# A change to a kernel

A Trainium2 kernel in Tile for eight cores. Each change is traced through the code before it is run; then its result is given, and at the end why.

## The inputs

From the reference program:

~~~python
kernel_name = 'mk_decoder_postln_d1_seqx_r4_506d6e'
~~~

The reference program's inputs, by name, type and shape, before any split over the cores:

~~~text
x: bfloat16 [32, 128, 256]
ctx_1024: bfloat16 [32, 128, 256]
L0_attn_W_xproj: bfloat16 [96, 256]
L0_attn_W_dt: bfloat16 [256, 64]
L0_attn_b_dt: bfloat16 [256]
L0_attn_A_log: bfloat16 [256, 16]
L0_xattn_Wq: bfloat16 [256, 256]
L0_xattn_Wk: bfloat16 [256, 256]
L0_xattn_Wv: bfloat16 [256, 256]
L0_xattn_Wo: bfloat16 [256, 256]
L0_xattn_ln_gamma: bfloat16 [256]
L0_xattn_ln_beta: bfloat16 [256]
L0_ffn_Wg: bfloat16 [256, 8]
L0_ffn_W1: bfloat16 [8, 256, 1024]
L0_ffn_b1: bfloat16 [8, 1024]
L0_ffn_W2: bfloat16 [8, 1024, 256]
L0_ffn_b2: bfloat16 [8, 256]
~~~

## The kernel

This version passes the check below.

~~~python
import contextlib
import itertools
import concourse.bass as bass
import concourse.tile as tile
from concourse import mybir
BF = mybir.dt.bfloat16
F32 = mybir.dt.float32
ALU = mybir.AluOpType
ACT = mybir.ActivationFunctionType
AX = mybir.AxisListType
ALL = ("core_a", "core_b", "hbm")
GROUPS = [list(range(8))]
P = 128
NB = 4
D = 256
NS = 16
NH = 16
NE = 8
FF = 1024
KTOP = 1024
EPS = 1e-5
def input_shard_spec():
    return {
        "x": (ALL, None, None),
        "ctx_1024": (ALL, None, None),
    }
def kernel(tc: tile.TileContext, ins: dict, outs: list) -> None:
    nc = tc.nc
    with contextlib.ExitStack() as st:
        build(tc, nc, ins, outs[0], st)
def build(tc, nc, ins, out, st):
    ET = mybir.EngineType
    pid = nc.sync.partition_id()
    pid_v = nc.vector.partition_id()
    pid_g = nc.gpsimd.partition_id()
    cp = st.enter_context(tc.sbuf_pool(name="const", bufs=1))
    wp = st.enter_context(tc.sbuf_pool(name="work", bufs=2))
    sp = st.enter_context(tc.sbuf_pool(name="small", bufs=4))
    dp = st.enter_context(tc.tile_pool(name="dram", bufs=1, space=bass.MemoryType.DRAM))
    ps = st.enter_context(tc.psum_pool(name="ps", bufs=2))
    man = contextlib.ExitStack()
    man.enter_context(tc.manual_schedule(engines={ET.PE, ET.Activation, ET.DVE, ET.Pool, ET.SP}))
    def psum_dbx():
        return ps.tile([P, 512], F32, name="dbx", tag="big", bufs=6)
    def psum_y():
        return ps.tile([P, 256], F32, name="yacc", tag="yacc", bufs=1)
    def psum_big():
        return ps.tile([P, 512], F32, name="big", tag="big", bufs=6)
    def psum_sm(shape, dt=F32):
        return ps.tile(shape, dt, name="sm", tag="sm", bufs=1)
    ones = cp.tile([P, P], BF, name="ones")
    nc.vector.memset(ones[:], 1.0)
    ident = cp.tile([P, P], BF, name="ident")
    nc.gpsimd.affine_select(
        out=ident[:], in_=ones[:], compare_op=ALU.is_equal, fill=0.0, base=0, pattern=[[-1, P]], channel_multiplier=1
    )
    def transpose(dst, src, n):
        nc.tensor.transpose(dst, src, ident[0:n, 0:n])
    warm = ps.tile([P, P], F32, name="warm", tag="yacc", bufs=1)
    for _ in range(28):
        nc.tensor.matmul(warm[:], ones[:], ones[:], start=True, stop=True)
    x_g = [cp.tile([P, 2, D], BF, name=f"x_sb{g}") for g in range(2)]
    x_sb = [x_g[b // 2][:, b % 2] for b in range(NB)]
    xr = ins["x"][:].rearrange("b t d -> t b d")
    wx_n = cp.tile([96, D], BF, name="wx_n")
    nc.scalar.dma_start(out=wx_n[:], in_=ins["L0_attn_W_xproj"][:])
    nc.sync.dma_start(out=x_g[0][:], in_=xr[:, 0:2])
    wdt_n = cp.tile([P, 2, 64], BF, name="wdt_n")
    nc.scalar.dma_start(out=wdt_n[:], in_=ins["L0_attn_W_dt"][:].rearrange("(k p) r -> p k r", p=P))
    alog = cp.tile([P, 2, NS], BF, name="alog")
    nc.sync.dma_start(out=alog[:], in_=ins["L0_attn_A_log"][:].rearrange("(k p) n -> p k n", p=P))
    vec_n = cp.tile([6, P], BF, name="vec_n")
    nc.scalar.dma_start(out=vec_n[0:2, :], in_=ins["L0_attn_b_dt"][:].rearrange("(k p) -> k p", p=P))
    nc.scalar.dma_start(out=vec_n[2:4, :], in_=ins["L0_xattn_ln_gamma"][:].rearrange("(k p) -> k p", p=P))
    nc.scalar.dma_start(out=vec_n[4:6, :], in_=ins["L0_xattn_ln_beta"][:].rearrange("(k p) -> k p", p=P))
    nc.sync.dma_start(out=x_g[1][:], in_=xr[:, 2:4])
    c_sb = cp.tile([P, NB, D], BF, name="c_sb")
    nc.sync.dma_start(out=c_sb[:], in_=ins["ctx_1024"][:].rearrange("b t d -> t b d"))
    w_n = {}
    for nm in ("Wk", "Wv", "Wq", "Wo"):
        w_n[nm] = cp.tile([P, 2, D], BF, name="n_" + nm)
    def load_w(nm):
        nc.sync.dma_start(out=w_n[nm][:], in_=ins["L0_xattn_" + nm][:].rearrange("(k p) d -> p k d", p=P))
    negA = cp.tile([P, 2, NS], F32, name="negA")
    nc.scalar.activation(negA[:], alog[:], ACT.Exp)
    wxT = cp.tile([P, 2, 96], BF, name="wxT")
    t = psum_sm([P, 2, 96], BF)
    for k in range(2):
        transpose(t[:, k], wx_n[:, k * P : (k + 1) * P], 96)
    nc.vector.tensor_copy(wxT[:], t[:])
    xT = cp.tile([P, 2, NB, P], BF, name="xT")
    for g in range(2):
        t = psum_big()[:].bitcast(BF).rearrange("p (k b l) -> p k b l", k=4, b=2)[:, 0:2]
        for bb in range(2):
            for k in range(2):
                transpose(t[:, k, bb], x_sb[2 * g + bb][:, k * P : (k + 1) * P], P)
        nc.vector.tensor_copy(xT[:, :, 2 * g : 2 * g + 2], t)
    wdtT = cp.tile([64, 2, P], BF, name="wdtT")
    t = psum_sm([64, 2, P], BF)
    for k in range(2):
        transpose(t[:, k], wdt_n[:, k, :], P)
    nc.vector.tensor_copy(wdtT[:], t[:])
    vT_ps = psum_sm([P, 6], BF)
    transpose(vT_ps[:], vec_n[:], 6)
    vT = cp.tile([P, 6], F32, name="vT")
    nc.vector.tensor_copy(vT[:], vT_ps[:])
    xTf = xT[:].rearrange("p k b l -> p k (b l)")
    dtl = cp.tile([64, NB * P], BF, name="dtl")
    pl = psum_big()
    for k in range(2):
        nc.tensor.matmul(pl[0:64, :], wxT[:, k, 0:64], xTf[:, k, :], start=(k == 0), stop=(k == 1))
    nc.vector.tensor_copy(dtl[:], pl[0:64, :])
    pz = [psum_dbx(), psum_dbx()]
    delta_t = [cp.tile([P, NB, P], BF, name=f"delta{dt}") for dt in range(2)]
    delta = [[delta_t[dt][:, 2 * g : 2 * g + 2] for dt in range(2)] for g in range(2)]
    for dt in range(2):
        nc.tensor.matmul(pz[dt][:], wdtT[:, dt, :], dtl[:], start=True, stop=True)
        nc.scalar.activation(
            delta_t[dt][:].rearrange("p b l -> p (b l)"), pz[dt][:], ACT.Softplus, bias=vT[:, dt : dt + 1]
        )
    nc.scalar.preload_act_table_set("natural_log_exp_and_others")
    def act_e(*args, **kw):
        return nc.scalar.activation(*args, **kw).ins
    pb = psum_sm([P, NB, NS])
    for b in range(NB):
        for k in range(2):
            nc.tensor.matmul(pb[:, b, :], xT[:, k, b], wxT[:, k, 64:80], start=(k == 0), stop=(k == 1))
    b_tok = cp.tile([P, NB, NS], BF, name="b_tok")
    nc.vector.tensor_copy(b_tok[:], pb[:])
    pc = psum_big()
    for k in range(2):
        nc.tensor.matmul(pc[0:16, :], wxT[:, k, 80:96], xTf[:, k, :], start=(k == 0), stop=(k == 1))
    cT = cp.tile([16, NB, P], BF, name="cT")
    nc.vector.tensor_copy(cT[:].rearrange("n b l -> n (b l)"), pc[0:16, :])
    u = [cp.tile([P, D], BF, name=f"u{b}") for b in range(NB)]
    c_dram = dp.tile([NB, NS, P], BF, name="c_dram")
    bdiag = [[None] * 4 for _ in range(NB)]
    def make_u(b):
        t = psum_sm([P, D], BF)
        for dt in range(2):
            transpose(t[:, dt * P : (dt + 1) * P], delta[b // 2][dt][:, b % 2, :], P)
        nc.vector.tensor_tensor(u[b][:], t[:], x_sb[b], ALU.mult)
    def make_bdiag(b, c, eng):
        bd = wp.tile([P, 4, P], BF, name="bdiag", tag="bdiag", bufs=8)
        bsrc = b_tok[:, b, c * 4 : c * 4 + 4].unsqueeze(2).to_broadcast([P, 4, P])
        if eng is nc.gpsimd:
            nc.gpsimd.affine_select(
                out=bd[:], in_=bsrc, compare_op=ALU.is_equal, fill=0.0, base=0, pattern=[[0, 4], [-1, P]], channel_multiplier=1
            )
        else:
            eng.tensor_tensor(bd[:], ident[:].unsqueeze(1).to_broadcast([P, 4, P]), bsrc, ALU.mult)
        bdiag[b][c] = bd
    a_t = {}
    def make_a_tile(g, dt, c):
        a = cp.tile([P, 2, 4, P], BF, name="a", tag=f"a{dt}{c}")
        nc.gpsimd.memset(a[:, :, :, 0:1], 0.0)
        a_t[g, dt, c] = a
    def exp_a(g, dt, n):
        act_e(
            a_t[g, dt, n // 4][:, :, n % 4, 1:P],
            delta[g][dt][:, :, 1:P],
            ACT.Exp,
            scale=negA[:, dt, n : n + 1],
        )
    for dt in range(2):
        for c in range(4):
            make_a_tile(0, dt, c)
    nc.vector.tensor_scalar(negA[:], negA[:], -1.0, None, ALU.mult)
    make_u(0)
    make_bdiag(0, 0, nc.vector)
    for c in range(1, 4):
        make_bdiag(0, c, nc.gpsimd)
    for n in range(4):
        exp_a(0, 0, n)
    for b in range(1, NB):
        make_u(b)
    c_bc = []
    def load_cbc(b):
        cb = cp.tile([P, NS * P], BF, name="c_bc", tag="cbc", bufs=2)
        nc.sync.dma_start(
            out=cb[:], in_=c_dram[b].rearrange("n l -> (n l)").unsqueeze(0).to_broadcast([P, NS * P])
        )
        c_bc.append(cb)
    nc.sync.dma_start(out=c_dram[:].rearrange("b n l -> n b l"), in_=cT[:])
    load_w("Wk")
    load_cbc(0)
    load_w("Wv")
    load_w("Wq")
    load_cbc(1)
    load_w("Wo")
    wg = cp.tile([P, 2, NE], BF, name="wg")
    nc.sync.dma_start(out=wg[:], in_=ins["L0_ffn_Wg"][:].rearrange("(k p) e -> p k e", p=P))
    wgc = cp.tile([P, 2, 1], BF, name="wgc")
    nc.sync.dma_start(
        out=wgc[:], in_=ins["L0_ffn_Wg"][:].rearrange("(k p) e -> p k e", p=P)[:, :, bass.ds(pid, 1)]
    )
    b1_n = cp.tile([64, P], BF, name="b1_n")
    nc.sync.dma_start(out=b1_n[:], in_=ins["L0_ffn_b1"][:].rearrange("e (f p) -> (e f) p", p=P))
    b2_sb = cp.tile([NE, D], BF, name="b2_sb")
    nc.sync.dma_start(out=b2_sb[:], in_=ins["L0_ffn_b2"][:])
    w1a = cp.tile([P, NE, 2, FF], BF, name="w1a")
    w2a = cp.tile([P, NE, 8, D], BF, name="w2a")
    w1 = [w1a[:, e] for e in range(NE)]
    w2 = [w2a[:, e] for e in range(NE)]
    for e in range(NE):
        nc.sync.dma_start(out=w1[e], in_=ins["L0_ffn_W1"][e].rearrange("(k p) f -> p k f", p=P))
        nc.sync.dma_start(out=w2[e], in_=ins["L0_ffn_W2"][e].rearrange("(k p) d -> p k d", p=P))
        if e == 3:
            load_cbc(2)
    load_cbc(3)
    hm = cp.tile([P, 8], BF, name="hm")
    nc.gpsimd.affine_select(
        out=hm[:], in_=ones[:, 0:8], compare_op=ALU.is_ge, fill=0.0, base=0, pattern=[[-16, 8]], channel_multiplier=1
    )
    nc.gpsimd.affine_select(
        out=hm[:], in_=hm[:], compare_op=ALU.is_ge, fill=0.0, base=15, pattern=[[16, 8]], channel_multiplier=-1
    )
    qsc = cp.tile([P, 4], F32, name="qsc")
    nc.gpsimd.tensor_scalar(qsc[:], vT[:, 2:6], 0.25, None, ALU.mult)
    iota_p = cp.tile([P, 1], F32, name="iota_p")
    nc.gpsimd.iota(iota_p[:], pattern=[[0, 1]], base=0, channel_multiplier=1, allow_small_or_imprecise_dtypes=True)
    nhalf = cp.tile([P, 1], F32, name="nhalf")
    nc.gpsimd.memset(nhalf[:], -0.5)
    eps_t = cp.tile([P, 1], F32, name="eps_t")
    nc.gpsimd.memset(eps_t[:], EPS)
    last_exp = [None]
    def ln_stats(src, late=False):
        stt = sp.tile([P, 6], F32, name="bnst")
        nc.vector.bn_stats(stt[:], src)
        mv = sp.tile([P, 2], F32, name="bnmv")
        nc.vector.bn_aggr(mv[:], stt[:])
        rs = sp.tile([P, 2], F32, name="rstd")
        if late:
            nc.gpsimd.tensor_scalar(rs[:, 1:2], mv[:, 1:2], EPS, None, ALU.add)
            nc.gpsimd.tensor_tensor(rs[:, 0:1], rs[:, 1:2], nhalf[:], ALU.pow)
        else:
            act_e(rs[:, 1:2], mv[:, 1:2], ACT.Ln, bias=eps_t[:])
            last_exp[0] = act_e(rs[:, 0:1], rs[:, 1:2], ACT.Exp, scale=-0.5)
        return mv, rs
    def ln_nmr(mr):
        mv, rs = mr
        nm = sp.tile([P, 2], F32, name="nm")
        nc.scalar.activation(nm[:, 1:2], mv[:, 0:1], ACT.Copy, scale=-1.0)
        nc.scalar.activation(nm[:, 0:1], nm[:, 1:2], ACT.Copy, scale=rs[:, 0:1])
        return nm
    def ln_apply_act(dst, src, mr, nm):
        nc.scalar.activation(dst, src, ACT.Identity, scale=mr[1][:, 0:1], bias=nm[:, 0:1])
    def ln_apply(dst, src, mr):
        mv, rs = mr
        nc.vector.tensor_scalar(dst, src, mv[:, 0:1], rs[:, 0:1], ALU.subtract, ALU.mult)
    wT = {}
    def make_wT(nm):
        wT[nm] = cp.tile([P, 2, D], BF, name="T_" + nm)
        t = psum_big()[:].bitcast(BF).rearrange("p (k d) -> p k d", k=4)[:, 0:2]
        for ki in range(2):
            for ko in range(2):
                transpose(t[:, ki, ko * P : (ko + 1) * P], w_n[nm][:, ko, ki * P : (ki + 1) * P], P)
        nc.vector.tensor_copy(wT[nm][:], t)
    kmask = {}
    v_aug = {}
    def kv(b):
        t = psum_sm([P, 2, P], BF)
        for k in range(2):
            transpose(t[:, k], c_sb[:, b, k * P : (k + 1) * P], P)
        cTb = wp.tile([P, 2, P], BF, name="cTb")
        nc.scalar.copy(cTb[:], t[:])
        yield
        pk = psum_big()
        for k in range(2):
            nc.tensor.matmul(pk[:, 0:D], cTb[:, k], wT["Wk"][:, k], start=(k == 0), stop=(k == 1))
        for k in range(2):
            nc.tensor.matmul(pk[:, D : 2 * D], cTb[:, k], wT["Wv"][:, k], start=(k == 0), stop=(k == 1))
        yield
        mr = ln_stats(pk[:, 0:D], late=(b == 3))
        nm = ln_nmr(mr) if b == 2 else None
        va = cp.tile([P, NH, 17], BF, name=f"vaug{b}")
        nc.gpsimd.memset(va[:, :, 16:17], 1.0)
        vcopy = nc.vector.tensor_copy if b < 2 else nc.scalar.copy
        vcopy(va[:, :, 0:16], pk[:, D : 2 * D].rearrange("p (h d) -> p h d", h=NH))
        v_aug[b] = va
        yield
        kn = wp.tile([P, D], BF, name="kn")
        if b == 2:
            ln_apply_act(kn[:], pk[:, 0:D], mr, nm)
        else:
            ln_apply(kn[:], pk[:, 0:D], mr)
        t = psum_sm([P, 2, P], BF)
        for k in range(2):
            transpose(t[:, k], kn[:, k * P : (k + 1) * P], P)
        kT = wp.tile([P, 2, P], BF, name="kT", bufs=2)
        if b < 2:
            yield
        for k in range(2):
            if b < 2:
                nc.vector.tensor_scalar(
                    kT[:, k], t[:, k], vT[:, 2 + k : 3 + k], vT[:, 4 + k : 5 + k], ALU.mult, ALU.add
                )
            else:
                nc.scalar.activation(
                    kT[:, k], t[:, k], ACT.Identity, scale=vT[:, 2 + k : 3 + k], bias=vT[:, 4 + k : 5 + k]
                )
        if b >= 2:
            yield
        km = cp.tile([P, 2, 8, P], BF, name="kmask", bufs=2)
        kmask[b] = km
        def mask_part(k, q):
            nc.gpsimd.tensor_tensor(
                km[:, k, q * 4 : q * 4 + 4],
                kT[:, k].unsqueeze(1).to_broadcast([P, 4, P]),
                hm[:, q * 4 : q * 4 + 4].unsqueeze(2).to_broadcast([P, 4, P]),
                ALU.mult,
            )
        mask_part(0, 0)
        mask_part(0, 1)
        yield
        mask_part(1, 0)
        mask_part(1, 1)
        yield
    negm = []
    for i in range(2):
        nm_t = cp.tile([P, P], BF, name=f"negm{i}")
        nc.gpsimd.memset(nm_t[:], 0.0)
        negm.append(nm_t)
    x2m12 = cp.tile([P, 2, D], BF, name="x2m12")
    x2m0 = cp.tile([P, D], BF, name="x2m0")
    x2m3 = cp.tile([P, D], BF, name="x2m3")
    x2m = [x2m0[:], x2m12[:, 0], x2m12[:, 1], x2m3[:]]
    xm = [cp.tile([P, 2, P], BF, name=f"xm{b}") for b in range(NB)]
    x2T = [cp.tile([P, 2, P], BF, name=f"x2T{b}") for b in range(NB)]
    pys = {}
    pd = {}
    def dbx(j):
        b, dt, ng = j // 8, (j % 8) // 4, j % 4
        pd[j] = psum_dbx()
        nc.tensor.matmul(
            pd[j][:],
            u[b][:, dt * P : (dt + 1) * P],
            bdiag[b][ng][:].rearrange("p n l -> p (n l)"),
            start=True,
            stop=True,
        )
    hcs = {}
    def ymm(b, q):
        dt, g2 = q // 2, q % 2
        if q == 0:
            pys[b] = psum_y()
            nc.tensor.matmul(pys[b][:], ident[:], x_sb[b], start=True, stop=True)
        for n in range(8):
            nc.tensor.matmul(
                pys[b][:, dt * P : (dt + 1) * P],
                hcs[b, q][:, n * P : (n + 1) * P],
                ident[:],
                start=False,
                stop=(g2 == 1 and n == 7),
                skip_group_check=True,
            )
    POOL_HC = {(b, q) for b in range(3) for q in (0, 1, 2)} | {(3, 0)}
    def stage1(b):
        for q in range(4):
            dt, g2 = q // 2, q % 2
            h = wp.tile([P, 8 * P], BF, name="h", bufs=2)
            for g in range(2):
                j = b * 8 + q * 2 + g
                nc.vector.tensor_tensor_scan(
                    h[:, g * 512 : (g + 1) * 512],
                    a_t[b // 2, dt, g2 * 2 + g][:, b % 2].rearrange("p n l -> p (n l)"),
                    pd[j][:],
                    0.0,
                    ALU.mult,
                    ALU.add,
                )
                if 0 < j < 30:
                    dbx(j + 2)
                if g == 0:
                    hc = wp.tile([P, 8 * P], BF, name="hc", bufs=3)
                    hcs[b, q] = hc
                    if q >= 2:
                        ymm(b, q - 2)
                sl = slice(g * 512, (g + 1) * 512)
                if (b, q) in POOL_HC:
                    nc.gpsimd.tensor_tensor(
                        hc[:, sl], h[:, sl], c_bc[b][:, g2 * 1024 + g * 512 : g2 * 1024 + (g + 1) * 512], ALU.mult
                    )
                elif g == 1:
                    nc.vector.tensor_tensor(hc[:], h[:], c_bc[b][:, g2 * 1024 : (g2 + 1) * 1024], ALU.mult)
                yield
        ymm(b, 2)
        ymm(b, 3)
        yield
    def attention(b):
        cpy = nc.vector.tensor_copy if b == 3 else nc.scalar.copy
        x1 = wp.tile([P, D], BF, name="x1")
        mr = ln_stats(pys[b][:], late=(b == 2))
        nm = ln_nmr(mr) if b == 1 else None
        yield
        if b == 1:
            ln_apply_act(x1[:], pys[b][:], mr, nm)
        else:
            ln_apply(x1[:], pys[b][:], mr)
        t = psum_sm([P, 2, P], BF)
        for k in range(2):
            transpose(t[:, k], x1[:, k * P : (k + 1) * P], P)
        x1T = wp.tile([P, 2, P], BF, name="x1T")
        cpy(x1T[:], t[:])
        pq = psum_big()[:, 0:D]
        for k in range(2):
            nc.tensor.matmul(pq, x1T[:, k], wT["Wq"][:, k], start=(k == 0), stop=(k == 1))
        yield
        mr = ln_stats(pq, late=(b >= 2))
        nm = ln_nmr(mr) if b == 1 else None
        yield
        qn = wp.tile([P, D], BF, name="qn")
        if b == 1:
            ln_apply_act(qn[:], pq, mr, nm)
        else:
            ln_apply(qn[:], pq, mr)
        t = psum_sm([P, 2, P], BF)
        for k in range(2):
            transpose(t[:, k], qn[:, k * P : (k + 1) * P], P)
        qT = wp.tile([P, 2, P], BF, name="qT")
        for k in range(2):
            if b == 3:
                nc.vector.tensor_scalar(
                    qT[:, k], t[:, k], qsc[:, k : k + 1], qsc[:, 2 + k : 3 + k], ALU.mult, ALU.add
                )
            else:
                nc.scalar.activation(
                    qT[:, k], t[:, k], ACT.Identity, scale=qsc[:, k : k + 1], bias=qsc[:, 2 + k : 3 + k]
                )
        mx = sp.tile([P, NH], F32, name="mx")
        def smax(c):
            s_ps = psum_big()
            nc.tensor.matmul(
                s_ps[:],
                qT[:, c // 2],
                kmask[b][:, c // 2, (c % 2) * 4 : (c % 2) * 4 + 4, :].rearrange("p h k -> p (h k)"),
                start=True,
                stop=True,
            )
            return s_ps
        def smax2(c, s_ps):
            nc.vector.tensor_reduce(
                mx[:, c * 4 : (c + 1) * 4], s_ps[:].rearrange("p (h k) -> p h k", h=4), AX.X, ALU.max
            )
        if b < 3:
            yield
        s0 = smax(0)
        s1 = smax(1)
        yield
        smax2(0, s0)
        s2 = smax(2)
        smax2(1, s1)
        s3 = smax(3)
        yield
        smax2(2, s2)
        smax2(3, s3)
        ngm = negm[b % 2]
        nc.vector.tensor_scalar(ngm[:, 0:NH], mx[:], -1.0, None, ALU.mult)
        t = psum_sm([P, P], BF)
        transpose(t[:], ngm[:], P)
        mT = wp.tile([P, P], BF, name="mT")
        cpy(mT[:], t[:])
        ats_ = {}
        def st_exp(c):
            st_ps = psum_big()
            for hh in range(4):
                h = c * 4 + hh
                o = st_ps[:, hh * P : (hh + 1) * P]
                nc.tensor.matmul(o, kmask[b][:, c // 2, h % 8, :], qT[:, c // 2], start=True, stop=False)
                nc.tensor.matmul(o, ident[:, h : h + 1].to_broadcast([P, P]), mT[:], start=False, stop=True)
            at = wp.tile([P, 512], BF, name="at", bufs=2)
            act_e(at[:], st_ps[:], ACT.Exp)
            ats_[c] = at
        yield
        st_exp(0)
        st_exp(1)
        yield
        pctx = psum_big()[:, 0 : NH * 17].rearrange("p (h d) -> p h d", h=NH)
        def ctx(c):
            for hh in range(4):
                h = c * 4 + hh
                nc.tensor.matmul(
                    pctx[:, h, :], ats_[c][:, hh * P : (hh + 1) * P], v_aug[b][:, h, :], start=True, stop=True
                )
        if b == 3:
            st_exp(2)
            st_exp(3)
            ctx(0)
            ctx(1)
        else:
            ctx(0)
            st_exp(2)
            ctx(1)
            st_exp(3)
        yield
        ctx(2)
        ctx(3)
        yield
        rc = sp.tile([P, NH, 1], F32, name="rc")
        nc.vector.reciprocal(rc[:], pctx[:, :, 16:17])
        cn = wp.tile([P, NH, 16], BF, name="cn")
        nc.vector.tensor_tensor(cn[:], pctx[:, :, 0:16], rc[:].to_broadcast([P, NH, 16]), ALU.mult)
        t = psum_sm([P, 2, P], BF)
        cnf = cn[:].rearrange("p h d -> p (h d)")
        for k in range(2):
            transpose(t[:, k], cnf[:, k * P : (k + 1) * P], P)
        cnT = wp.tile([P, 2, P], BF, name="cnT")
        cpy(cnT[:], t[:])
        po = psum_big()[:, 0:D]
        nc.tensor.matmul(po, ident[:], x1[:], start=True, stop=False)
        for k in range(2):
            nc.tensor.matmul(po, cnT[:, k], wT["Wo"][:, k], start=False, stop=(k == 1))
        yield
        mr = ln_stats(po, late=(b >= 1))
        nm = ln_nmr(mr) if b == 1 else None
        yield
        x2 = wp.tile([P, D], BF, name="x2")
        if b == 1:
            ln_apply_act(x2[:], po, mr, nm)
        else:
            ln_apply(x2[:], po, mr)
        t = psum_sm([P, 2, P], BF)
        for k in range(2):
            transpose(t[:, k], x2[:, k * P : (k + 1) * P], P)
        cpy(x2T[b][:], t[:])
        gather_x2(b)
        yield
    wgr = cp.tile([P, 2, P], BF, name="wgr")
    rng = cp.tile([P, 1], F32, name="rng")
    b1T = cp.tile([P, 64], F32, name="b1T")
    phalf = cp.tile([P, 1], F32, name="phalf")
    nc.gpsimd.memset(phalf[:], 0.5)
    NR = 3
    steps = [cp.tile([P, 1], F32, name=f"step{r}") for r in range(NR)]
    lom = [cp.tile([P, 1], F32, name=f"lom{r}") for r in range(NR)]
    tpre = [cp.tile([P, 1], F32, name=f"tpre{r}") for r in range(NR)]
    tp = [cp.tile([P, 1], F32, name=f"tp{r}") for r in range(NR)]
    lo = [cp.tile([P, 1], F32, name=f"lo{r}") for r in range(NR + 1)]
    def setup():
        nc.gpsimd.tensor_copy(wgr[:], wgc[:].to_broadcast([P, 2, P]))
        yield
        pn = psum_sm([P, 65])
        for k in range(2):
            nc.tensor.matmul(pn[:, 0:1], wgr[:, k], wgc[:, k], start=(k == 0), stop=(k == 1))
        nc.scalar.activation(rng[:], pn[:, 0:1], ACT.Copy, bias=1e-20)
        nc.gpsimd.tensor_tensor(rng[:], rng[:], phalf[:], ALU.pow)
        for r in range(NR):
            nc.gpsimd.tensor_scalar(steps[r][:], rng[:], R2 / (128.0 ** (r + 1)), None, ALU.mult)
        nc.gpsimd.tensor_scalar(lo[0][:], rng[:], -R2 / 2, None, ALU.mult)
        nc.gpsimd.tensor_tensor(tp[0][:], iota_p[:], steps[0][:], ALU.mult)
        nc.gpsimd.tensor_tensor(tp[0][:], tp[0][:], lo[0][:], ALU.add)
        yield
        t = psum_sm([P, 64], BF)
        transpose(t[:], b1_n[:], 64)
        nc.scalar.copy(b1T[:], t[:])
        yield
    R2 = 32.0 * 1.02
    s01 = cp.tile([P, 2, 2, 512], F32, name="s01", tag="s01")
    s_all = [s01[:, 0], s01[:, 1]] + [cp.tile([P, 2, 512], F32, name=f"s_all{b}")[:] for b in (2, 3)]
    s_loc = [cp.tile([P, NE], F32, name=f"s_loc{b}") for b in range(NB)]
    ev = {}
    junk = cp.tile([P, 1024], mybir.dt.uint8, name="junk")
    junk2 = cp.tile([P, 1024], BF, name="junk2", tag="junk2")
    cnt0 = cp.tile([P, 5], F32, name="cnt0")
    def gather_x2(b):
        ev[b] = wp.tile([P, 8, 2 * P], BF, name="ev", tag="ev", bufs=2)
        with tc.collective(replica_groups=GROUPS, shared_outs=[ev[b][:]], sems=1) as cc:
            inc = cc.remote_dma_broadcast_einops(
                ev[b][:],
                x2T[b][:].rearrange("p k t -> p (k t)"),
                remote_sem=cc.sems[0],
                repeat="R p f -> S p R f",
            )
            cc.wait_inc(cc.sems[0], inc, acquire=[ev[b][:]], expected_ns=3500)
    def logits(b, count=False):
        for half in range(2):
            pr = psum_big()
            for k in range(2):
                nc.tensor.matmul(
                    pr[:].rearrange("p (r t) -> p r t", r=4),
                    wgr[:, k],
                    ev[b][:, half * 4 : (half + 1) * 4, k * P : (k + 1) * P],
                    start=(k == 0),
                    stop=(k == 1),
                )
            nc.scalar.copy(s_all[b][:, half], pr[:])
            if count:
                nc.vector.tensor_scalar(
                    junk[:, 0:512], pr[:], tp[0][:, 0:1], 0.0, ALU.is_ge, ALU.add, accum_out=cnt0[:, 3 + half : 4 + half]
                )
    def mix(b):
        for k in range(2):
            eng, pd_ = (nc.gpsimd, pid_g) if b == 0 else (nc.vector, pid_v)
            eng.tensor_copy(
                xm[b][:, k].rearrange("p (r t) -> p r t", r=8), ev[b][:, :, bass.ds(pd_ * 16 + k * P, 16)]
            )
        yield
        if b == 3:
            t = psum_big()[:].bitcast(BF).rearrange("p (k t) -> p k t", k=8)[:, 0:2]
        else:
            t = psum_sm([P, 2, P], BF)[:]
        for k in range(2):
            transpose(t[:, k], xm[b][:, k], P)
        nc.scalar.copy(x2m[b], t.rearrange("p k t -> p (k t)"))
        pl = psum_big()[:, 0:NE] if b == 3 else psum_sm([P, NE])[:]
        for k in range(2):
            nc.tensor.matmul(pl, xm[b][:, k], wg[:, k], start=(k == 0), stop=(k == 1))
        nc.scalar.copy(s_loc[b][:], pl)
        yield
    o_sb = {}
    def make_o(b):
        o = cp.tile([P, NE, D], BF, name=f"o{b}")
        o_sb[b] = [o[:, e] for e in range(NE)]
    def ffn_single(b):
        make_o(b)
        prev = None
        pend = []
        def flush():
            while pend:
                dst, po = pend.pop()
                nc.scalar.copy(dst, po[:, 0:D])
        def l1(e, hf, hid):
            ph = psum_dbx()
            for f4 in range(4):
                f = hf * 4 + f4
                for k in range(2):
                    nc.tensor.matmul(
                        ph[:, f4 * P : (f4 + 1) * P],
                        w1[e][:, k, f * P : (f + 1) * P],
                        xm[b][:, k],
                        start=(k == 0),
                        stop=(k == 1),
                    )
            for f4 in range(4):
                f = hf * 4 + f4
                nc.scalar.activation(
                    hid[:, f], ph[:, f4 * P : (f4 + 1) * P], ACT.Gelu, bias=b1T[:, e * 8 + f : e * 8 + f + 1]
                )
        def l2(e, hid, po, hf):
            for f in range(hf * 4, hf * 4 + 4):
                nc.tensor.matmul(po[:, 0:D], hid[:, f], w2[e][:, f], start=(f == 0), stop=(f == 7))
            if hf == 1:
                pend.append((o_sb[b][e], po))
        for e in range(NE + 1):
            if e < NE:
                hid = wp.tile([P, 8, P], BF, name="hid", bufs=2)
                l1(e, 0, hid)
                flush()
                yield
            if prev is not None:
                po = psum_dbx()
                l2(*prev, po, 0)
                yield
            if e < NE:
                l1(e, 1, hid)
                yield
            if prev is not None:
                l2(*prev, po, 1)
                yield
            prev = (e, hid)
        flush()
        yield
    thr = cp.tile([P, NE, 1], F32, name="thr")
    def count(dst, b, r):
        nc.vector.tensor_scalar(
            junk[:],
            s_all[b].rearrange("p h t -> p (h t)"),
            tp[r][:, 0:1],
            0.0,
            ALU.is_ge,
            ALU.add,
            accum_out=dst,
        )
    def thr_pre(r):
        nc.vector.tensor_tensor(lom[r][:], lo[r][:], steps[r][:], ALU.subtract)
        if r + 1 < NR:
            nc.vector.scalar_tensor_tensor(tpre[r][:], iota_p[:], steps[r + 1][:, 0:1], lom[r][:], ALU.mult, ALU.add)
    def thr_counts(r):
        cd = cp.tile([P, 2], F32, name=f"cd{r}")
        sg = cp.tile([P, 2], F32, name=f"sg{r}")
        for i, b in enumerate((2, 3)):
            nc.scalar.activation(
                junk2[:],
                s_all[b].rearrange("p h t -> p (h t)"),
                ACT.Sign,
                scale=-1.0,
                bias=tp[r][:],
                accum_out=sg[:, i : i + 1],
            )
        for i in range(2):
            count(cd[:, i : i + 1], i, r)
        thr_pre(r)
        return cd, sg
    def thr_end(r, cnts):
        cs = cp.tile([P, 1], F32, name=f"cs{r}")
        ind = cp.tile([P, 1], BF, name=f"ind{r}")
        if r == 0:
            nc.vector.tensor_reduce(cs[:], cnt0[:], AX.X, ALU.add)
            nc.vector.tensor_scalar(ind[:], cs[:], float(KTOP) - 0.5, None, ALU.is_ge)
        else:
            cd, sg = cnts
            c2 = cp.tile([P, 2], F32, name=f"cc{r}")
            nc.vector.scalar_tensor_tensor(c2[:], sg[:], -0.5, cd[:], ALU.mult, ALU.add, accum_out=cs[:])
            nc.vector.tensor_scalar(ind[:], cs[:], float(KTOP) - 0.5 - 1024.0, None, ALU.is_ge)
        pj = psum_sm([P, 1])
        nc.tensor.matmul(pj[:], ones[:], ind[:], start=True, stop=True)
        if r + 1 < NR:
            nc.vector.scalar_tensor_tensor(
                tp[r + 1][:], pj[:], steps[r][:, 0:1], tpre[r][:], ALU.mult, ALU.add
            )
        nc.vector.scalar_tensor_tensor(lo[r + 1][:], pj[:], steps[r][:, 0:1], lom[r][:], ALU.mult, ALU.add)
    gm = cp.tile([P, NB, NE], F32, name="gm")
    gmb = cp.tile([P, NB, NE], BF, name="gmb")
    gt = cp.tile([P, NB, NE], F32, name="gt")
    msk = cp.tile([P, NB, NE], F32, name="msk")
    def thresholds():
        with tc.collective(replica_groups=GROUPS, shared_outs=[thr[:]], sems=1) as cc:
            inc = cc.remote_dma_broadcast_einops(
                thr[:], lo[NR][:], remote_sem=cc.sems[0], repeat="R p f -> S p R f"
            )
            cc.wait_inc(cc.sems[0], inc, acquire=[thr[:]], expected_ns=600)
    def gate_vals(b):
        nc.scalar.activation(gt[:, b], s_loc[b][:], ACT.Tanh, scale=0.5)
        nc.vector.tensor_scalar(gt[:, b], gt[:, b], 0.5, 0.5, ALU.mult, ALU.add)
    def gates():
        for b in (1, 2, 3, 0):
            nc.vector.tensor_tensor(msk[:, b], s_loc[b][:], thr[:].rearrange("p e o -> p (e o)"), ALU.is_ge)
        nc.vector.tensor_tensor(gm[:], gt[:], msk[:], ALU.mult)
        nc.vector.tensor_copy(gmb[:], gm[:])
    NSP = 3
    upper = cp.tile([P, P], BF, name="upper")
    nc.gpsimd.affine_select(
        out=upper[:], in_=ones[:], compare_op=ALU.is_ge, fill=0.0, base=0, pattern=[[1, P]], channel_multiplier=-1
    )
    iota_s = cp.tile([P, P], BF, name="iota_s")
    nc.gpsimd.iota(
        iota_s[:], pattern=[[1, P]], base=1, channel_multiplier=0, allow_small_or_imprecise_dtypes=True
    )
    posm = cp.tile([P, NSP, NE], F32, name="posm")
    cnt_i = cp.tile([1, 1], mybir.dt.int32, name="cnt_i")
    def ranks():
        mskb = cp.tile([P, NB, NE], BF, name="mskb")
        nc.vector.tensor_copy(mskb[:], msk[:])
        pr = psum_sm([P, 4, NE])
        nc.tensor.matmul(pr[:, 0:3], upper[:], mskb[:, 1:4], start=True, stop=True)
        nc.tensor.matmul(
            pr[:, 1:3], ones[:], mskb[:, 1:2].to_broadcast([P, 2, NE]), start=False, stop=True, skip_group_check=True
        )
        nc.tensor.matmul(pr[:, 2:3], ones[:], mskb[:, 2:3], start=False, stop=True, skip_group_check=True)
        nc.vector.tensor_tensor(posm[:], pr[:, 0:3], msk[:, 1:4], ALU.mult)
        pc = psum_sm([P, NE])
        for b in range(1, 4):
            nc.tensor.matmul(pc[:], ones[:], mskb[:, b], start=(b == 1), stop=(b == 3))
        cm = cp.tile([P, 1], F32, name="cm")
        nc.vector.tensor_reduce(cm[:], pc[:], AX.X, ALU.max)
        nc.vector.tensor_copy(cnt_i[:], cm[0:1, :])
    accs = []
    gmT = cp.tile([NE, NB, P], BF, name="gmT")
    def acc_start():
        a12 = psum_dbx()
        a3 = psum_y()
        accs.extend([a12[:, 0:D], a12[:, D : 2 * D], a3[:]])
        nc.tensor.matmul(a12[:], ident[:], x2m12[:].rearrange("p b d -> p (b d)"), start=True, stop=True)
        nc.tensor.matmul(a3[:], ident[:], x2m3[:], start=True, stop=True)
        t = psum_sm([NE, NB, P], BF)
        for b in range(NB):
            transpose(t[:, b], gmb[:, b], P)
        nc.vector.tensor_copy(gmT[:], t[:])
        yield
        for i in range(NSP):
            nc.tensor.matmul(accs[i], gmT[:, i + 1], b2_sb[:], start=False, stop=True, skip_group_check=True)
        yield
    def cut(ap, e):
        return ap[:, e : e + 1] if isinstance(e, int) else ap[:, bass.ds(e, 1)]
    def sp_gather(e, shift=0):
        pt = wp.tile([P, NSP, P], BF, name="pt", bufs=2)
        for i in range(NSP):
            pos = cut(posm[:, i], e)
            if shift:
                pos_s = sp.tile([P, 1], F32, name="pos_s")
                nc.vector.tensor_scalar(pos_s[:], pos, -float(shift), None, ALU.add)
                pos = pos_s[:]
            nc.vector.tensor_scalar(pt[:, i], iota_s[:], pos, None, ALU.is_equal)
        pg = psum_big()
        for k in range(2):
            for i in range(NSP):
                nc.tensor.matmul(
                    pg[:, k * P : (k + 1) * P],
                    x2m[i + 1][:, k * P : (k + 1) * P],
                    pt[:, i],
                    start=(i == 0),
                    stop=(i == NSP - 1),
                )
        for i in range(NSP):
            nc.tensor.matmul(pg[:, 256:257], pt[:, i], cut(gmb[:, i + 1], e), start=(i == 0), stop=(i == NSP - 1))
        xe = wp.tile([P, 2, P], BF, name="xe")
        nc.vector.tensor_copy(xe[:].rearrange("p k t -> p (k t)"), pg[:, 0:256])
        gs = sp.tile([P, 1], F32, name="gs")
        nc.vector.tensor_copy(gs[:], pg[:, 256:257])
        tp_ = psum_sm([P, NSP, P], BF)
        for i in range(NSP):
            transpose(tp_[:, i], pt[:, i], P)
        ptT = wp.tile([P, NSP, P], BF, name="ptT")
        nc.vector.tensor_copy(ptT[:], tp_[:])
        return xe, gs, ptT
    def sp_l1(e, xe):
        hid = wp.tile([P, 8, P], BF, name="hid", bufs=2)
        for hf in range(2):
            ph = psum_big()
            for f4 in range(4):
                f = hf * 4 + f4
                for k in range(2):
                    if isinstance(e, int):
                        w = w1[e][:, k, f * P : (f + 1) * P]
                    else:
                        w = w1a[:].rearrange("p e k f -> p (e k f)")[
                            :, bass.ds(e * (2 * FF) + (k * FF + f * P), P)
                        ]
                    nc.tensor.matmul(ph[:, f4 * P : (f4 + 1) * P], w, xe[:, k], start=(k == 0), stop=(k == 1))
            for f4 in range(4):
                f = hf * 4 + f4
                if isinstance(e, int):
                    bias = b1T[:, e * 8 + f : e * 8 + f + 1]
                else:
                    bias = b1T[:, bass.ds(e * 8 + f, 1)]
                nc.scalar.activation(hid[:, f], ph[:, f4 * P : (f4 + 1) * P], ACT.Gelu, bias=bias)
        return hid
    def sp_l2(e, hid, gs):
        po = psum_big()
        for f in range(8):
            if isinstance(e, int):
                w = w2[e][:, f]
            else:
                w = w2a[:].rearrange("p e f d -> p (e f d)")[:, bass.ds(e * (8 * D) + f * D, D)]
            nc.tensor.matmul(po[:, 0:D], hid[:, f], w, start=(f == 0), stop=(f == 7))
        oe = wp.tile([P, D], BF, name="oe")
        nc.vector.tensor_scalar(oe[:], po[:, 0:D], gs[:], None, ALU.mult)
        return oe
    def sp_scatter(ptT, oe):
        for i in range(NSP):
            nc.tensor.matmul(accs[i], ptT[:, i], oe[:], start=False, stop=True, skip_group_check=True)
    def combine(b):
        pr = psum_big()[:, 0:D]
        nc.tensor.matmul(pr, ident[:], x2m[b], start=True, stop=False)
        nc.tensor.matmul(pr, gmT[:, b], b2_sb[:], start=False, stop=False)
        dga = cp.tile([P, 8, P], BF, name="dg", tag="junk2")
        for h in range(2):
            dg = dga[:, h * 4 : h * 4 + 4]
            for e4 in range(4):
                e = h * 4 + e4
                nc.vector.tensor_scalar(dg[:, e4], ident[:], gm[:, b, e : e + 1], None, ALU.mult)
            yield
            for e4 in range(4):
                e = h * 4 + e4
                nc.tensor.matmul(pr, dg[:, e4], o_sb[b][e], start=False, stop=(e == NE - 1))
        yield
        mr = ln_stats(pr, late=True)
        yield
        x3 = wp.tile([P, D], BF, name="x3")
        ln_apply(x3[:], pr, mr)
        send([(b, x3)])
        store(b, nc.sync)
        yield
    out1 = out[:].rearrange("(R b) (r t) d -> b R t r d", b=NB, t=16)
    out2 = out[:].rearrange("(R b) (r t) d -> R t b r d", b=NB, t=16)
    fin = {}
    def make_fin(b):
        if b < 2:
            fin[b] = wp.tile([P, 8, D], BF, name=f"fin{b}", tag="ev", bufs=2)[:]
        else:
            f23 = cp.tile([P, 2, 8, D], BF, name="fin23", tag="s01")
            fin[2], fin[3], fin["23"] = f23[:, 0], f23[:, 1], f23
    def send(groups):
        for b, _ in groups:
            if b < 3:
                make_fin(b)
        with tc.collective(replica_groups=GROUPS, shared_outs=[fin[b] for b, _ in groups], sems=len(groups)) as cc:
            incs = []
            for i, (b, x3) in enumerate(groups):
                incs.append(
                    cc.remote_dma_broadcast_einops(fin[b], x3[:], remote_sem=cc.sems[i], repeat="R p f -> S p R f")
                )
            for i, (b, x3) in enumerate(groups):
                cc.wait_inc(cc.sems[i], incs[i], acquire=[fin[b]], expected_ns=3500)
    def store(b, eng2=nc.scalar):
        for R in range(8):
            eng = nc.sync if R % 2 == 0 else eng2
            if b < 2:
                eng.dma_start(out=out1[b, R], in_=fin[b][R * 16 : (R + 1) * 16])
            else:
                eng.dma_start(
                    out=out2[R, :, 2:4].rearrange("t b r d -> t (b r) d"),
                    in_=fin["23"][R * 16 : (R + 1) * 16].rearrange("p b r d -> p (b r) d"),
                )
    def finish_sparse():
        mv = cp.tile([P, NSP, 2], F32, name="mv3")
        stt = cp.tile([P, NSP, 6], F32, name="bnst3")
        for i in range(NSP):
            nc.vector.bn_stats(stt[:, i], accs[i])
        for i in range(NSP):
            nc.vector.bn_aggr(mv[:, i], stt[:, i])
        rs = cp.tile([P, NSP, 1], F32, name="rs3")
        nc.gpsimd.tensor_scalar(rs[:], mv[:, :, 1:2], EPS, None, ALU.add)
        nc.gpsimd.tensor_tensor(rs[:], rs[:], nhalf[:].unsqueeze(1).to_broadcast([P, NSP, 1]), ALU.pow)
        groups = []
        for i in range(NSP):
            x3 = wp.tile([P, D], BF, name="x3s", bufs=3)
            nc.vector.tensor_scalar(x3[:], accs[i], mv[:, i, 0:1], rs[:, i], ALU.subtract, ALU.mult)
            groups.append((i + 1, x3))
        send(groups)
        store(1)
        store(2)
    def adv(g, n=1):
        for _ in range(n):
            if next(g, "end") == "end":
                return False
        return True
    def acts(lst):
        for f in lst:
            f()
            yield
    def exp_iter(g):
        for dt in range(2):
            for n in range(NS):
                if g == 0 and dt == 0 and n < 4:
                    continue
                if g == 1 and n % 4 == 0:
                    make_a_tile(1, dt, n // 4)
                exp_a(g, dt, n)
                yield
    ex0 = exp_iter(0)
    ex1 = exp_iter(1)
    kvg = [kv(b) for b in range(NB)]
    mx = [mix(b) for b in range(NB)]
    atg = [attention(b) for b in range(NB)]
    def bd(b, c):
        return lambda: make_bdiag(b, c, nc.gpsimd)
    def kvs(b):
        return lambda: adv(kvg[b])
    def wt(nm):
        return lambda: make_wT(nm)
    def mk_u(b):
        return lambda: make_u(b)
    side = {
        0: {
            0: [wt("Wk"), kvs(0), bd(1, 0)],
            1: [wt("Wv"), kvs(0)],
            2: [kvs(0), kvs(1)],
            3: [kvs(0), kvs(1), bd(1, 1)],
            4: [kvs(0), kvs(1)],
            5: [kvs(0), kvs(1), bd(1, 2)],
            6: [kvs(1), wt("Wq")],
            7: [kvs(1), bd(1, 3), wt("Wo")],
        },
        1: {
            0: [],
            1: [bd(2, 0)],
            2: [bd(2, 1)],
            4: [bd(2, 2)],
            6: [bd(2, 3)],
        },
        2: {
            0: [bd(3, 0)],
            1: [bd(3, 1)],
            3: [kvs(2), bd(3, 2)],
            4: [kvs(2), bd(3, 3)],
            5: [kvs(2)],
            6: [kvs(2)],
            7: [kvs(2)],
        },
        3: {
            0: [kvs(2)],
            1: [kvs(3)],
            2: [kvs(3)],
            3: [kvs(3)],
            4: [kvs(3)],
            5: [kvs(3)],
            6: [kvs(3)],
        },
    }
    stp = setup()
    ffn0 = ffn_single(0)
    ex1_n = {1: [0, 4, 4, 4, 4, 4, 2, 2], 2: [0, 2, 2, 2, 2, 0, 0, 0]}
    adv(ex0, 4)
    for j in range(3):
        dbx(j)
    for b in range(NB):
        s = stage1(b)
        for i in range(8):
            adv(s)
            if b == 3 and i == 7:
                adv(s)
            if b >= 2 and i < 5:
                adv(atg[b - 2])
            for f in side[b].get(i, ()):
                f()
            if b >= 1:
                adv(atg[b - 1])
            if b == 3 and i == 7:
                adv(atg[2])
            if b == 2 and i in (1, 3, 5):
                adv(stp)
            if b == 2 and i >= 6:
                adv(mx[0])
            if b == 3 and 1 <= i <= 6:
                adv(ffn0)
            if b == 3 and i == 6:
                nc.scalar.preload_act_table_set("natural_log_exp_and_others")
            if b == 3 and i == 5:
                logits(0)
            if b == 0:
                adv(ex0, 4)
            elif b in (1, 2):
                adv(ex1, ex1_n[b][i])
        if b < 3:
            adv(s)
    units = {0: 2, 2: 1, 3: 1, 4: 1, 9: 1, 10: 1}
    for i in range(12):
        adv(atg[3])
        if i in (0, 1, 2, 4):
            adv(atg[2])
        if i == 2:
            count(cnt0[:, 0:1], 0, 0)
        adv(ffn0, units.get(i, 0))
        if i == 1:
            logits(1)
        if i == 4:
            nc.scalar.preload_act_table_set("natural_log_exp_and_others")
            adv(mx[1])
        if i == 6:
            count(cnt0[:, 1:2], 1, 0)
        if i == 8:
            adv(mx[1])
        if i == 7:
            nc.scalar.preload_act_table_set("gelu_and_others")
            logits(2)
        if i in (9, 10):
            adv(mx[2])
    adv(mx[1])
    adv(mx[2])
    count(cnt0[:, 2:3], 2, 0)
    thr_pre(0)
    adv(ffn0, 2)
    for b in range(3):
        gate_vals(b)
    logits(3, count=True)
    adv(mx[3])
    thr_end(0, None)
    for r in (1, 2):
        c = thr_counts(r)
        if r == 1:
            adv(mx[3])
        adv(ffn0)
        thr_end(r, c)
        if r == 1:
            gate_vals(3)
        adv(ffn0)
    thresholds()
    adv(ffn0, 2)
    gates()
    ranks()
    ast = acc_start()
    adv(ast)
    g = sp_gather(0)
    adv(ffn0)
    adv(ast)
    prev = None
    cmb = combine(0)
    for e in range(NE):
        xe, gs, ptT = g
        hid = sp_l1(e, xe)
        if prev is not None:
            sp_scatter(*prev)
        adv(ffn0)
        if e + 1 < NE:
            g = sp_gather(e + 1)
        if not adv(ffn0):
            adv(cmb)
        oe = sp_l2(e, hid, gs)
        if not adv(ffn0):
            adv(cmb)
        prev = (ptT, oe)
    cnt_v = nc.values_load(cnt_i[:], min_val=0, max_val=NSP * P)
    sp_scatter(*prev)
    man.close()
    st.enter_context(tc.manual_schedule(engines={ET.SP}))
    with tc.If(cnt_v > P):
        with tc.For_i(0, NE, 1) as ei:
            for r in (1, 2):
                xe, gs, ptT = sp_gather(ei, r * P)
                hid = sp_l1(ei, xe)
                sp_scatter(ptT, sp_l2(ei, hid, gs))
    finish_sparse()
~~~

## The check

Each version is built for the chip and then run in the instruction-level simulator with its race detector on. The run must end, and the outputs must be finite and agree with the reference within bounds. A version can fail by a data race, a semaphore race, a deadlock, NaN or inf, wrong values, a read of memory that it has not written, or a refusal by the build. The simulator fills memory that was never written with NaN and refuses most reads of bytes that still belong to an earlier tile. Tile gives a tile its slot at its first write; tiles of one tag take their slots in the order in which the code first writes them, while other ready work may be reordered; a deadlock over slots is found when the kernel is built.

## Change 1, to the kernel above

~~~diff
--- before.py
+++ after.py
@@ -390,7 +390,7 @@
     def attention(b):
         cpy = nc.vector.tensor_copy if b == 3 else nc.scalar.copy
         x1 = wp.tile([P, D], BF, name="x1")
-        mr = ln_stats(pys[b][:], late=(b == 2))
+        mr = ln_stats(pys[b][:], late=(b >= 2))
         nm = ln_nmr(mr) if b == 1 else None
         yield
         if b == 1:
@@ -583,11 +583,11 @@
                     start=(k == 0),
                     stop=(k == 1),
                 )
-            nc.scalar.copy(s_all[b][:, half], pr[:])
             if count:
                 nc.vector.tensor_scalar(
                     junk[:, 0:512], pr[:], tp[0][:, 0:1], 0.0, ALU.is_ge, ALU.add, accum_out=cnt0[:, 3 + half : 4 + half]
                 )
+            nc.scalar.copy(s_all[b][:, half], pr[:])
     def mix(b):
         for k in range(2):
             eng, pd_ = (nc.gpsimd, pid_g) if b == 0 else (nc.vector, pid_v)
@@ -1014,7 +1014,7 @@
                 adv(ex1, ex1_n[b][i])
         if b < 3:
             adv(s)
-    units = {0: 2, 2: 1, 3: 1, 4: 1, 9: 1, 10: 1}
+    units = {0: 2, 2: 1, 4: 1, 10: 1}
     for i in range(12):
         adv(atg[3])
         if i in (0, 1, 2, 4):
@@ -1024,7 +1024,7 @@
         adv(ffn0, units.get(i, 0))
         if i == 1:
             logits(1)
-        if i == 4:
+        if i == 2:
             nc.scalar.preload_act_table_set("natural_log_exp_and_others")
             adv(mx[1])
         if i == 6:
@@ -1040,7 +1040,7 @@
     adv(mx[2])
     count(cnt0[:, 2:3], 2, 0)
     thr_pre(0)
-    adv(ffn0, 2)
+    adv(ffn0, 3)
     for b in range(3):
         gate_vals(b)
     logits(3, count=True)
~~~

### Trace

1. Hunks in order.
   - `attention`: the first `ln_stats` for b=3 becomes late, so `rs` in the `rstd` tag is made by Pool instead of ACT.
   - `logits`: the DVE count on `pr` now precedes the ACT copy (`big` tag, `cnt0`, `s_all`).
   - `units` loses keys 3 and 9, so `ffn0` moves later (`big`, `hid`).
   - The table preload and the first `adv(mx[1])` move from i=4 to i=2.
   - `adv(ffn0, 2)` becomes 3.

2. Late statistics. Pool runs `rs[:, 1:2] = mv + EPS`, then `ALU.pow` with `nhalf`. Both operands are SBUF; `bn_stats` on DVE still does the PSUM read. `nhalf` is memset long before. `ln_apply` reads `rs[:, 0:1]`, which is written. Legal.

3. `logits(3, count=True)`. Both consumers only read `pr`, one bank, from two engines. The Trainium skill says two engines on one bank × quadrant collide even when both read; Tile orders a same-bank pair, now DVE first. `tp[0]` comes from `setup`, advanced three times at b=2. `cnt0[:, 3:5]` is still written before `thr_end(0)`. Closed.

4. Does `mix(1)` at i=2 come too early? Attention for b<3 has 13 steps: 8 during b=2 and 5 during b=3, so `gather_x2(1)` is issued at b=3, i=4. `logits(1)` at i=1 already reads `ev[1]`. `ev[3]` reuses that slot only at i=11. Closed.

5. Does a Gelu fall between the preloads at i=2 and i=7? The steps of `ffn_single` are: 1 and 2 for e=0; then for e=1..7 step A (`l1(e,0)`, number 4e−1), B (`l2` first half of e−1), C (`l1(e,1)`), D (`l2` second half); then 31, 32 and the last flush, 33. Six run at b=3. Now i=0 runs 7 and 8, i=2 runs 9, i=4 runs 10 (a D, no Gelu), i=10 runs 11. None falls between.

6. Does the `po` of step 8, now flushed only at step 11, exhaust `big` (6 slots)? At i=1: `po`, `pq`, attention 2's `po` and two `pr` make 5. At i=7: `po`, two `st_ps`, `pctx` and two `pr` make 6. It fits.

7. Steps of `ffn0` done before the sparse loop. Before the change: 6+7+2+4+2+1 = 22. After it: 6+5+3+4+2+1 = 21. The loop makes three `adv(ffn0)` calls per trip, two before `sp_l2` and one after. The generator still ends in trip 4, and `combine` gets 8 calls for its 5 steps, so `o_sb` is complete.

8. Is the phase harmless for `hid`? Both `ffn_single` and `sp_l1` use `wp.tile([P, 8, P], BF, name="hid", bufs=2)`: one pool, one default tag, two slots. From A(e) to D(e), `hid(e-1)` and `hid(e)` are both live.

9. Original phases. Trip 0 begins after step 22 (D), with one live; 23 and 24 run, then `sp_l2`, then 25. Trip 1 begins after C; 26 (D) precedes `sp_l2`. Trip 2 begins after 28 (B); 29 and 30 (D) precede `sp_l2`. Trip 3 begins after 31, with only `hid(7)` live. No trip begins right after an A.

10. New phases.
   - Trip 0 begins after 21 (C): 22 (D) frees `hid(4)`, 23 is A for e=6, then `sp_l2(0)`, then 24.
   - Trip 1 begins after 24 (B): 25 and 26 (D) free `hid(5)` for the sparse tile, then `sp_l2(1)`, then 27, A for e=7.
   - Trip 2 begins after 27: `hid(6)` and `hid(7)` hold both slots. `sp_l1(2)` needs a third tile on its first Gelu.

11. Can either slot come free? `hid(6)` is last read by step 30 and `hid(7)` by step 32. Trip 2 issues 28 (B), `sp_gather(3)`, 29 (C), then `oe = sp_l2(e, hid, gs)`, and only then step 30. PE and ACT are both in `manual_schedule`, and `man.close()` comes after the loop, so PE keeps code order. `sp_l2(2)` reads the sparse `hid`; ACT cannot write it until PE passes step 30; PE cannot reach 30 past `sp_l2(2)`. The cycle closes.

12. Could ACT's order break it? The blocked Gelu also heads step 29's Gelus, and neither `hid(6)` nor `hid(7)` is released by ACT. No escape.

13. Ranking: the slot cycle on `hid` in trip 2 is certain on the fixed order and is found when the kernel is built, ahead of any run. The other hunks close. The forecast is a deadlock.

Verdict before the run: it deadlocks (chance of passing: 4 in 100).

### Result

The version deadlocked.

~~~text
concourse.bass_interp.DeadlockException: Deadlock detected!
Tile hid_2114 (needed by I-2124, InstActivation from kernel.py::826) is waiting for a slot of tag 'hid' (without tag= or offset=, a tile's tag is its name) of pool 'work' (bufs=2); all of that tag's slots are held by hid_1986, hid_2099.
If the tiles on a line above must be live at the same time, raise bufs= for their tag or give some of them another tag.
Core 0, ins I-2125, InstActivation from kernel.py::826 deadlocked waiting for instruction I-2124, InstActivation from kernel.py::826 to start in instruction I-2125
Core 0, ins I-2126, InstActivation from kernel.py::826 deadlocked waiting for instruction I-2125, InstActivation from kernel.py::826 to start in instruction I-2126
Core 0, ins I-2139, InstActivation from kernel.py::826 deadlocked waiting 
~~~

## Trying a fix

Steps 10 and 11 found it: likely `hid_1986` is `hid(6)`, `hid_2099` is `hid(7)`, and `hid_2114` is the third tile, of `sp_l1(2)`. The message is cut. Calling `adv(ffn0, 4)` restores 22 steps before the loop and keeps `units` as changed.

~~~diff
--- before.py
+++ after.py
@@ -1041,5 +1041,5 @@
     count(cnt0[:, 2:3], 2, 0)
     thr_pre(0)
-    adv(ffn0, 3)
+    adv(ffn0, 4)
     for b in range(3):
         gate_vals(b)
~~~

Step 15 again runs before `logits(3, count=True)`, so every later `ffn0` step and all sparse trips take their original places, with two `hid` tiles live at most. Steps 12 to 15 are now adjacent; the flush in 15 follows D in 14, and `big` has room. The other risk is a fault hidden in the early `mix(1)`, the late statistics or the swapped count; each seems ordered by Tile. Chance of passing: 90 in 100.

The patched version passed the check.

The run confirms that the 22nd step before the sparse loop cures the slot cycle; the patched version was not run on a chip. `ffn0` has again done 15 steps before `logits(3, count=True)`, so the change's delay of it ends there; before that call, steps 10 to 13 stay later than in the kernel before the change. The words "with two `hid` tiles live at most" hold only for the tiles that have a slot. With 22 steps a third tile is still asked for while both slots are held: in trip 0 `hid(6)` waits for `sp_l2(0)`, in trip 1 `hid(7)` waits for `sp_l2(1)`, and in trips 1 and 2 the sparse tile waits for steps 26 and 30. Each of these releases comes before the first read of the waiting tile, so PE reaches it. The late statistics, swapped count and earlier `mix(1)` passed only together. Restoring key 9 in `units` would likewise give 22.

## Why change 1 failed

The rule comes from the code and the message: a third live tile of a two-slot tag waits for a release, and under `manual_schedule` that release must not stand behind the waiting write, on its own engine, or behind a reader of the waiting tile. In the kernel before the change, trip 2 began after step 28 and ran steps 29 and 30 before `sp_l2`, so expert 6's tile was released in time; that phase was the protection.

On a chip. The build stops while the instructions are being ordered, so no program exists and nothing reaches a chip.

The trace in hindsight. The forecast was right, by the real cause. Steps 10 and 11 decided it and hold. Recounted, the sums 22 and 21, the 33 steps of `ffn_single` and the 13 steps of attention hold.

Step 7 is false in "still ends in trip 4": in the kernel before the change, and in the patched version, 32 and 33 run in trip 3 and the third call there finds the end, giving `combine` 9 calls. Only with the change unrepaired would it end in trip 4, with 8. Its conclusion that `combine` completes stands.

The patched version keeps the late statistics, the reordered count, the earlier preload and `mix(1)`, and the dropped keys of `units`, so the closures in steps 2, 3, 4 and 6 are borne out together by the check, none of them alone; that of step 5 rests on its count of steps.

To carry over. When a change shifts how many steps of a generator run before a loop that shares its tile tag, recount the phase of every trip: list the live tiles at each new allocation and check that a release comes, in fixed engine order, before the first read of the waiting tile and does not stand behind the waiting write itself.
